# Tensor-engine split fp16 products: term order and the waits on high and low halves across the GRU, attention and gated-state matmuls

A Trainium2 kernel in raw Bass, reviewed for correctness before it was run.

## The reference

~~~python
import numpy as np
import jax
import jax.numpy as jnp
def _softmax(x, axis=-1):
    return jax.nn.softmax(x, axis=axis)
def _gelu(x):
    return jax.nn.gelu(x, approximate=True)
def _silu(x):
    return jax.nn.silu(x)
def _sigmoid(x):
    return jax.nn.sigmoid(x)
def _layernorm(x, axis=-1, eps=1e-05):
    m = jnp.mean(x, axis=axis, keepdims=True)
    v = jnp.var(x, axis=axis, keepdims=True)
    return (x - m) / jnp.sqrt(v + eps)
def _scatter_add(tgt, idx, src, axis=0):
    return tgt.at[idx].add(src)
def _segment_sum(src, seg, n):
    return jax.ops.segment_sum(src, seg, n)
kernel_name = 'mk_rec_standalone_d1_rec_r8_4cb43b'
def setup_inputs(seed: int=0):
    np.random.seed(seed)
    _w = jnp.asarray
    def _rec_inputs():
        import jax
        import jax.numpy as jnp
        _rk = jax.random.key(seed)
        r_inputs = -0.000207405 + 0.999984 * jax.random.normal(jax.random.fold_in(_rk, 1), (2048, 51, 128), jnp.float32)
        return r_inputs
    r_inputs = _rec_inputs()
    def _L0_rec_setup():
        import jax, jax.numpy as jnp
        import numpy as np
        B, T, D, U = (512, 50, 128, 128)
        ATT_H1, ATT_H2 = (128, 64)
        DH1, DH2 = (256, 128)
        BN_EPS = 0.001
        LEAKY = 0.0003
        def _gru(x_seq, W, Ur, b):
            Xp = jnp.einsum('btd,dk->btk', x_seq, W) + b[0]
            h0 = jnp.zeros((x_seq.shape[0], Ur.shape[0]), x_seq.dtype)
            def step(h, xp):
                hp = h @ Ur + b[1]
                xz, xr, xh = jnp.split(xp, 3, axis=-1)
                hz, hr, hh = jnp.split(hp, 3, axis=-1)
                z = jax.nn.sigmoid(xz + hz)
                r = jax.nn.sigmoid(xr + hr)
                hc = jnp.tanh(xh + r * hh)
                hn = z * h + (1.0 - z) * hc
                return (hn, hn)
            _, hs = jax.lax.scan(step, h0, jnp.swapaxes(Xp, 0, 1))
            return jnp.swapaxes(hs, 0, 1)
        key = jax.random.key(seed)
        ks = iter(jax.random.split(key, 40))
        n = lambda shape, s=0.05: jax.random.normal(next(ks), shape, dtype=jnp.float32) * s
        DI = U + D
        return {'inputs': n((B, T + 1, D), 1.0), 'gru_W': n((D, 3 * U)), 'gru_U': n((U, 3 * U)), 'gru_b': n((2, 3 * U)), 'att_W1': n((4 * U, ATT_H1)), 'att_b1': n((ATT_H1,)), 'att_W2': n((ATT_H1, ATT_H2)), 'att_b2': n((ATT_H2,)), 'att_W3': n((ATT_H2, 1)), 'att_b3': n((1,)), 'au_Wu': n((U, U)), 'au_bu': n((U,)), 'au_Uu': n((U, U)), 'au_Wr': n((U, U)), 'au_br': n((U,)), 'au_Ur': n((U, U)), 'au_Wc': n((U, U)), 'au_bc': n((U,)), 'au_Uc': n((U, U)), 'bn_gamma': jnp.ones((DI,), jnp.float32), 'bn_beta': jnp.zeros((DI,), jnp.float32), 'bn_mean': jnp.zeros((DI,), jnp.float32), 'bn_var': jnp.ones((DI,), jnp.float32), 'd_W1': n((DI, DH1)), 'd_b1': n((DH1,)), 'd_W2': n((DH1, DH2)), 'd_b2': n((DH2,)), 'f_W': n((DH2, 1)), 'f_b': n((1,))}
    _L0_rec_all = _L0_rec_setup()
    _L0_rec_in = {k: v for k, v in _L0_rec_all.items() if k in ('gru_W', 'gru_U', 'gru_b', 'att_W1', 'att_b1', 'att_W2', 'att_b2', 'att_W3', 'att_b3', 'au_Wu', 'au_bu', 'au_Uu', 'au_Wr', 'au_br', 'au_Ur', 'au_Wc', 'au_bc', 'au_Uc', 'bn_gamma', 'bn_beta', 'bn_mean', 'bn_var', 'd_W1', 'd_b1', 'd_W2', 'd_b2', 'f_W', 'f_b')}
    del _L0_rec_all
    return {'r_inputs': r_inputs, 'L0_rec_gru_W': _L0_rec_in['gru_W'], 'L0_rec_gru_U': _L0_rec_in['gru_U'], 'L0_rec_gru_b': _L0_rec_in['gru_b'], 'L0_rec_att_W1': _L0_rec_in['att_W1'], 'L0_rec_att_b1': _L0_rec_in['att_b1'], 'L0_rec_att_W2': _L0_rec_in['att_W2'], 'L0_rec_att_b2': _L0_rec_in['att_b2'], 'L0_rec_att_W3': _L0_rec_in['att_W3'], 'L0_rec_att_b3': _L0_rec_in['att_b3'], 'L0_rec_au_Wu': _L0_rec_in['au_Wu'], 'L0_rec_au_bu': _L0_rec_in['au_bu'], 'L0_rec_au_Uu': _L0_rec_in['au_Uu'], 'L0_rec_au_Wr': _L0_rec_in['au_Wr'], 'L0_rec_au_br': _L0_rec_in['au_br'], 'L0_rec_au_Ur': _L0_rec_in['au_Ur'], 'L0_rec_au_Wc': _L0_rec_in['au_Wc'], 'L0_rec_au_bc': _L0_rec_in['au_bc'], 'L0_rec_au_Uc': _L0_rec_in['au_Uc'], 'L0_rec_bn_gamma': _L0_rec_in['bn_gamma'], 'L0_rec_bn_beta': _L0_rec_in['bn_beta'], 'L0_rec_bn_mean': _L0_rec_in['bn_mean'], 'L0_rec_bn_var': _L0_rec_in['bn_var'], 'L0_rec_d_W1': _L0_rec_in['d_W1'], 'L0_rec_d_b1': _L0_rec_in['d_b1'], 'L0_rec_d_W2': _L0_rec_in['d_W2'], 'L0_rec_d_b2': _L0_rec_in['d_b2'], 'L0_rec_f_W': _L0_rec_in['f_W'], 'L0_rec_f_b': _L0_rec_in['f_b']}
def reference(r_inputs, L0_rec_gru_W, L0_rec_gru_U, L0_rec_gru_b, L0_rec_att_W1, L0_rec_att_b1, L0_rec_att_W2, L0_rec_att_b2, L0_rec_att_W3, L0_rec_att_b3, L0_rec_au_Wu, L0_rec_au_bu, L0_rec_au_Uu, L0_rec_au_Wr, L0_rec_au_br, L0_rec_au_Ur, L0_rec_au_Wc, L0_rec_au_bc, L0_rec_au_Uc, L0_rec_bn_gamma, L0_rec_bn_beta, L0_rec_bn_mean, L0_rec_bn_var, L0_rec_d_W1, L0_rec_d_b1, L0_rec_d_W2, L0_rec_d_b2, L0_rec_f_W, L0_rec_f_b):
    import jax
    import jax.numpy as jnp
    def _L0_rec_ref(inputs, gru_W, gru_U, gru_b, att_W1, att_b1, att_W2, att_b2, att_W3, att_b3, au_Wu, au_bu, au_Uu, au_Wr, au_br, au_Ur, au_Wc, au_bc, au_Uc, bn_gamma, bn_beta, bn_mean, bn_var, d_W1, d_b1, d_W2, d_b2, f_W, f_b):
        import jax, jax.numpy as jnp
        import numpy as np
        B, T, D, U = (512, 50, 128, 128)
        ATT_H1, ATT_H2 = (128, 64)
        DH1, DH2 = (256, 128)
        BN_EPS = 0.001
        LEAKY = 0.0003
        def _gru(x_seq, W, Ur, b):
            Xp = jnp.einsum('btd,dk->btk', x_seq, W) + b[0]
            h0 = jnp.zeros((x_seq.shape[0], Ur.shape[0]), x_seq.dtype)
            def step(h, xp):
                hp = h @ Ur + b[1]
                xz, xr, xh = jnp.split(xp, 3, axis=-1)
                hz, hr, hh = jnp.split(hp, 3, axis=-1)
                z = jax.nn.sigmoid(xz + hz)
                r = jax.nn.sigmoid(xr + hr)
                hc = jnp.tanh(xh + r * hh)
                hn = z * h + (1.0 - z) * hc
                return (hn, hn)
            _, hs = jax.lax.scan(step, h0, jnp.swapaxes(Xp, 0, 1))
            return jnp.swapaxes(hs, 0, 1)
        hist = inputs[:, :-1, :]
        news = inputs[:, -1, :]
        hs = _gru(hist, gru_W, gru_U, gru_b)
        news_b = jnp.broadcast_to(news[:, None, :], hs.shape)
        emb = jnp.concatenate([hs, news_b - hs, news_b, hs * news_b], axis=-1)
        a = jax.nn.relu(jnp.einsum('bti,ij->btj', emb, att_W1) + att_b1)
        a = jax.nn.relu(jnp.einsum('bti,ij->btj', a, att_W2) + att_b2)
        ats = jax.nn.sigmoid(jnp.einsum('bti,ij->btj', a, att_W3) + att_b3)
        xu = jnp.einsum('btd,dk->btk', hs, au_Wu) + au_bu
        xr = jnp.einsum('btd,dk->btk', hs, au_Wr) + au_br
        xc = jnp.einsum('btd,dk->btk', hs, au_Wc) + au_bc
        def au_step(h, xs):
            xu_t, xr_t, xc_t, at_t = xs
            u = jax.nn.sigmoid(xu_t + h @ au_Uu)
            r = jax.nn.sigmoid(xr_t + h @ au_Ur)
            c = jnp.tanh(xc_t + r * (h @ au_Uc))
            u_ = at_t * u
            hn = (1.0 - u_) * h + u_ * c
            return (hn, None)
        h0 = jnp.zeros_like(hs[:, 0, :])
        xs = (jnp.swapaxes(xu, 0, 1), jnp.swapaxes(xr, 0, 1), jnp.swapaxes(xc, 0, 1), jnp.swapaxes(ats, 0, 1))
        h_final, _ = jax.lax.scan(au_step, h0, xs)
        x = jnp.concatenate([h_final, news], axis=-1)
        x = (x - bn_mean) * jax.lax.rsqrt(bn_var + BN_EPS) * bn_gamma + bn_beta
        x = x @ d_W1 + d_b1
        x = jnp.where(x >= 0, x, LEAKY * x)
        x = x @ d_W2 + d_b2
        x = jnp.where(x >= 0, x, LEAKY * x)
        y = jax.nn.sigmoid(x @ f_W + f_b)
        return y
    y = _L0_rec_ref(r_inputs, L0_rec_gru_W, L0_rec_gru_U, L0_rec_gru_b, L0_rec_att_W1, L0_rec_att_b1, L0_rec_att_W2, L0_rec_att_b2, L0_rec_att_W3, L0_rec_att_b3, L0_rec_au_Wu, L0_rec_au_bu, L0_rec_au_Uu, L0_rec_au_Wr, L0_rec_au_br, L0_rec_au_Ur, L0_rec_au_Wc, L0_rec_au_bc, L0_rec_au_Uc, L0_rec_bn_gamma, L0_rec_bn_beta, L0_rec_bn_mean, L0_rec_bn_var, L0_rec_d_W1, L0_rec_d_b1, L0_rec_d_W2, L0_rec_d_b2, L0_rec_f_W, L0_rec_f_b)
    return y
_drawn_inputs = setup_inputs
def setup_inputs(seed=0):
    import zlib
    import numpy as np
    out = dict(_drawn_inputs(seed))
    spreads = {'L0_rec_bn_gamma': (1.0, 0.6),
     'L0_rec_bn_beta': (0.0, 0.8),
     'L0_rec_bn_mean': (0.0, 0.797),
     'L0_rec_bn_var': (1.0, 0.6)}
    factors = {'L0_rec_gru_W': 8.0,
     'L0_rec_gru_U': 8.0,
     'L0_rec_gru_b': 8.0,
     'L0_rec_att_W1': 8.0,
     'L0_rec_att_b1': 8.0,
     'L0_rec_att_W2': 8.0,
     'L0_rec_att_b2': 34.486,
     'L0_rec_att_W3': 8.0,
     'L0_rec_au_Wu': 8.0,
     'L0_rec_au_bu': 22.207,
     'L0_rec_au_Uu': 8.0,
     'L0_rec_au_Wr': 8.0,
     'L0_rec_au_br': 31.238,
     'L0_rec_au_Ur': 8.0,
     'L0_rec_au_Wc': 8.0,
     'L0_rec_au_bc': 8.0,
     'L0_rec_au_Uc': 8.0,
     'L0_rec_d_b1': 7.849,
     'L0_rec_d_b2': 8.0}
    for name, (base, spread) in spreads.items():
        noise = np.random.default_rng([zlib.crc32(name.encode()), seed]).standard_normal(out[name].shape)
        drawn = base * np.exp(spread * noise) if base else spread * noise
        out[name] = jnp.asarray(drawn.astype(out[name].dtype))
    for name, factor in factors.items():
        out[name] = (out[name] * factor).astype(out[name].dtype)
    return out
~~~

## The kernel before

This version passed the check below.

Parts that the change does not touch are left out, as marked.

~~~python
from contextlib import ExitStack
import concourse.bass as bass
from concourse import mybir
ALU = mybir.AluOpType
ACT = mybir.ActivationFunctionType
F32 = mybir.dt.float32
F16 = mybir.dt.float16
I32 = mybir.dt.int32
P = 128
H = P // 2
CH = 512
NC = 4
LEAKY = 0.0003
BN_EPS = 0.001
RSQRT_MAGIC = float(0x5F3759DF)
NEWTON = 4
B_XH, B_A1, B_HH, B_R, B_A2, B_GHH, B_Z, B_GXH = range(8)
B_SCORE, B_GR, B_GU = B_R, B_R, B_Z
B_PAIR = (B_XH, B_A2)
B_R0, B_Z0, B_XH0 = (B_R, B_A2), (B_Z, B_GHH), (B_XH, B_HH)
B_NEWS = (B_GXH, B_A1, B_XH, B_A2)
B_HC = B_GHH
# ... lines 23 to 25 left out
NW = 15
# ... lines 27 to 32 left out
PACK_GRU, N_GRU = columns([("W", 3 * P), ("b", 6)])
PACK_STATE, N_STATE = columns([("U", 3 * P)])
PACK_ATT, N_ATT = columns([("W1a", P), ("W1b", P), ("W1c", P), ("W1d", P), ("W2", H), ("w3_row", H), ("w3", 1),
                           ("b1", 1), ("b2", 1), ("b3", 1)])
PACK_REST, N_REST = columns([("gated", 6 * P), ("b_gated", 3), ("gamma", 2), ("beta", 2), ("mean", 2), ("var", 2),
                             ("D1", 4 * P), ("D2", 2 * P), ("F", 1), ("b_d1", 2), ("b_d2", 1), ("b_f", 1)])
def rec_kernel(nc, xs, pack_gru, pack_state, pack_att, pack_rest, out):
    T = xs.shape[0] - 1
    NB = xs.shape[2]
    assert NB == NC * CH and xs.shape[1] == P
    ITEMS = NC * T
    LAG = 10
    HIST = 3 * NC
    LOOP_LO = 4 * NC
    LOOP_HI = ITEMS - NC
    LAST = ITEMS + LAG + 1
    TILED = 5
    SCORED = TILED + NC
    FIRST_SCORED = SCORED - 1
    EARLY = LAG + NC
    LOW_DVE = 2
    WARM = 10
    SPLIT_X, SPLIT_G = LAG - 2, LAG + 2
# ... lines 56 to 70 left out
    LAST_SCORED = ITEMS - NC + SCORED - 2
    with ExitStack() as ctx:
        def sb(name, shape, dt=F32):
            return ctx.enter_context(nc.sbuf_tensor(name, shape, dt))
        def sem(name):
            return ctx.enter_context(nc.semaphore(name))
# ... lines 77 to 118 left out
        score_rows = nc.dram_tensor("score_rows", (NC, CH), F32, kind="Internal").ap()
# ... lines 120 to 129 left out
        ps = ctx.enter_context(nc.psum_tensor("ps", [P, 8, CH], F32))
# ... lines 131 to 172 left out
        def _(sp):
            def load_x(step, c):
                return sp.dma_start(x32[:, c, :], xs[step, :, c * CH:(c + 1) * CH])
            def load_news(c):
                sp.dma_start(news[:, c, :], xs[T, :, c * CH:(c + 1) * CH]).then_inc(news_landed[c], 16)
# ... lines 178 to 185 left out
            def load_step(step, c):
                sp.wait_ge(xlo_ready, 4 * step + (c - 3))
                load_x(step, c).then_inc(x_landed[c], 16)
            def spread_scores(scored, used, stored):
                sp.wait_ge(s_ready, scored)
                if used is not None:
                    sp.wait_ge(gus_ready, used)
                sp.dma_start(score_rows[:, :], s_rows[0:P:P // NC, :]).then_inc(rows_stored, 16)
# ... lines 194 to 204 left out
            for c in range(NC):
                load_step(3, c)
                if c == 2:
                    spread_scores(NC, None, 16)
            with sp.Fori(4, T) as step:
                for c in range(NC):
# ... lines 211 to 219 left out
        def _(pool):
            g = nc.gpsimd
            g.memset(hn_hi[:, 0, :], 0.0).then_inc(warm, 1)
            g.memset(ones[:, :], 1.0).then_inc(zeroed, 1)
            g.memset(g32[:, :, :], 0.0).then_inc(zeroed, 1)
# ... lines 225 to 230 left out
            def state_news_low(item, count):
                k = item % 2
                pool.wait_ge(hnhi_ready, count)
                g.tensor_tensor(hn_lo[:, k, :], hn[:, k, :], hn_hi[:, k, :], ALU.subtract).then_inc(hnlo_ready, 1)
            def state_low(item, count):
                c = item % NC
                pool.wait_ge(hhi_ready, count)
                g.tensor_tensor(h_lo[:, item % HIST, :], h32[:, c, :], h_hi[:, item % HIST, :], ALU.subtract).then_inc(hlo_ready, 1)
            def input_low(item, count):
                c = item % NC
                pool.wait_ge(xhi_ready, count)
                g.tensor_tensor(x_lo[:, c, :], x32[:, c, :], x_hi[:, c, :], ALU.subtract).then_inc(xlo_ready, 1)
            def split_state():
                hi = w_hi[:, U_Z:U_Z + 3, :].rearrange("p k m -> p (k m)")
                lo = w_lo[:, U_Z:U_Z + 3, :].rearrange("p k m -> p (k m)")
                pool.wait_ge(state_landed, 16)
                g.tensor_copy(hi, p_state[:, :]).then_inc(state_half, 1)
                pool.wait_ge(state_half, 1)
                g.tensor_tensor(lo, p_state[:, :], hi, ALU.subtract).then_inc(state_split, 1)
            def early(low):
                if low + 2 >= NC:
# ... lines 252 to 258 left out
            def gated_share(item, count, step_count):
                pool.wait_ge(gu_ready, count)
                pool.wait_ge(score_landed, 4 * step_count)
                g.tensor_tensor(gus[:, item % 2, :], gu[:, item % 2, :], score[:, item % NC, :], ALU.mult).then_inc(gus_ready, 1)
            pool.wait_ge(xlo_ready, LOW_DVE)
            for c in range(LOW_DVE, NC):
                input_low(c, c + 1)
            split_state()
            def slot(s0, off):
                low = off + (s0 if isinstance(s0, int) else LOOP_LO)
                def at(lag):
                    return s0 + (off - lag + 1)
                def landed(lag):
                    return 4 * (s0 + (off - lag - (low - lag) % NC)) + 16
                if has(low - LAG - 4) and has(low - LAG - 4 + NC):
                    c = (low - LAG - 4) % NC
                    pool.wait_ge(ghi_ready, at(LAG + 4))
                    g.tensor_tensor(g_lo[:, c, :], g32[:, c, :], g_hi[:, c, :], ALU.subtract).then_inc(glo_ready, 1)
                if has(low - 1):
                    state_news(low - 1, at(1))
# ... lines 279 to 294 left out
            for s in range(EARLY, LOOP_LO):
                slot(s - s % NC, s % NC)
            with pool.Fori(LOOP_LO, LOOP_HI, HIST) as s0:
                for off in range(HIST):
                    slot(s0, off)
            for s in range(LOOP_HI, LAST):
                slot(s - s % NC, s % NC)
        @block.scalar
        def _(act):
# ... lines 304 to 307 left out
            def reset_first(c):
                act.wait_ge(r_pe, c + 1)
                a.activation(r[:, c % 2, :], ps[:, B_R0[c % 2], :], ACT.Sigmoid, bias=b_zr[:, 1:2]).then_inc(r_ready, 1)
            def candidate_first(c):
# ... lines 312 to 317 left out
            def state_high(item, count):
                act.wait_ge(h_ready, count)
                a.activation(h_hi[:, item % HIST, :], h32[:, item % NC, :], ACT.Copy).then_inc(hhi_ready, 1)
            def state_news_high(item, count):
                act.wait_ge(hn_ready, count)
                a.activation(hn_hi[:, item % 2, :], hn[:, item % 2, :], ACT.Copy).then_inc(hnhi_ready, 1)
            def relu_1_high(item, count):
                act.wait_ge(a1p_ready, count)
# ... lines 326 to 330 left out
            def input_high(item, landed, freed):
                c = item % NC
                act.wait_ge(x_landed[c], landed)
                if freed is not None:
                    act.wait_ge(z_pe, freed)
                a.activation(x_hi[:, c, :], x32[:, c, :], ACT.Copy).then_inc(xhi_ready, 1)
            def first_high(c):
                input_high(c, 16, None)
            def second_high(c):
                input_high(NC + c, 32, c + 1)
            def split_gated_high(k):
                act.wait_ge(rest_landed, 16)
                hi = w_hi[:, GW_U + 3 * k:GW_U + 3 * k + 3, :].rearrange("p k m -> p (k m)")
                a.activation(hi, p_rest[:, PACK_REST["gated"]][:, 3 * k * P:(3 * k + 3) * P], ACT.Copy).then_inc(gated_half, 1)
            first_high(0)
            first_high(1)
# ... lines 347 to 372 left out
            news_part(2)
            act.wait_ge(a1_pe, 1)
            state_news_high(2, 3)
            second_high(2)
# ... lines 377 to 382 left out
            def score_rows_of(count, stored):
                act.wait_ge(score_pe, count)
                if stored is not None:
                    act.wait_ge(rows_stored, stored)
                a.activation(s_rows[:, :], ps[:, B_SCORE, :], ACT.Sigmoid,
                             bias=p_att[:, PACK_ATT["b3"]]).then_inc(s_ready, NC)
            def early(low):
                if score_of(low - 1):
                    score_rows_of(scored(low - 1), None)
                if pairs_of(low - 1):
                    relu_2(0, paired(low - 1))
                    high_2(0, paired(low - 1))
                if has(low - LAG - 1):
                    act.wait_ge(gxh_pe, low - LAG)
                    a.activation(ps[:, B_GXH, :], ps[:, B_GXH, :], ACT.Tanh, bias=b_gated[:, 2:3]).then_inc(gc_ready, 1)
                act.wait_ge(r_pe, low + 1)
                a.activation(r[:, low % 2, :], ps[:, B_R, :], ACT.Sigmoid, bias=b_zr[:, 1:2]).then_inc(r_ready, 1)
                state_high(low - 1, low)
                if pairs_of(low - 1):
                    relu_2(1, paired(low - 1))
                    high_2(1, paired(low - 1))
                if has(low - LAG):
                    act.wait_ge(gu_pe, low - LAG + 1)
                    a.activation(gu[:, (low - LAG) % 2, :], ps[:, B_GU, :], ACT.Sigmoid, bias=b_gated[:, 0:1]).then_inc(gu_ready, 1)
                if low == NC:
                    news_part(3)
                    act.wait_ge(a1_pe, 2)
                    state_news_high(3, 4)
                    relu_1_high(1, 2)
# ... lines 412 to 420 left out
                if has(low - LAG - 3):
                    act.wait_ge(g_ready, low - LAG - 2)
                    a.activation(g_hi[:, (low - LAG - 3) % NC, :], g32[:, (low - LAG - 3) % NC, :], ACT.Copy).then_inc(ghi_ready, 1)
                input_high(low + 3, 16 * ((low + 3) // NC + 1), low)
                if low == SPLIT_X:
# ... lines 426 to 428 left out
            def slot(s0, off):
                low = off + (s0 if isinstance(s0, int) else LOOP_LO)
                def at(lag):
                    return s0 + (off - lag + 1)
                def late(lag):
                    return s0 + (off - lag + 1 - NC)
                if score_of(low - 1):
                    score_rows_of(scored(s0 + (off - 1)), 4 * scored(s0 + (off - 1)) - 16)
# ... lines 437 to 446 left out
                if has(low - 1):
                    state_high((low - 1) % HIST, at(1))
                if pairs_of(low - 1):
                    relu_2(1, paired(s0 + (off - 1)))
                    high_2(1, paired(s0 + (off - 1)))
                if has(low):
                    act.wait_ge(r_pe, at(0))
                    a.activation(r[:, low % 2, :], ps[:, B_R, :], ACT.Sigmoid, bias=b_zr[:, 1:2]).then_inc(r_ready, 1)
                if has(low - 2):
                    relu_1_high(low - 2, at(2))
                if has(low - 1):
                    state_news_high(low - 1, at(1))
                if has(low - LAG):
                    act.wait_ge(gu_pe, at(LAG))
                    a.activation(gu[:, (low - LAG) % 2, :], ps[:, B_GU, :], ACT.Sigmoid, bias=b_gated[:, 0:1]).then_inc(gu_ready, 1)
                if has(low + 3):
                    input_high(low + 3, 4 * (s0 + (off + 3 - (low + 3) % NC)) + 16, at(1))
# ... lines 464 to 467 left out
                if has(low - LAG - 3) and has(low - LAG - 3 + NC):
                    c = (low - LAG - 3) % NC
                    act.wait_ge(g_ready, at(LAG + 3))
                    a.activation(g_hi[:, c, :], g32[:, c, :], ACT.Copy).then_inc(ghi_ready, 1)
                if has(low - LAG):
                    act.wait_ge(gr_pe, late(LAG))
# ... lines 474 to 479 left out
            for s in range(EARLY, LOOP_LO):
                slot(s - s % NC, s % NC)
            with act.Fori(LOOP_LO, LOOP_HI, HIST) as s0:
                for off in range(HIST):
                    slot(s0, off)
            b_d1, b_d2 = p_rest[:, PACK_REST["b_d1"]], p_rest[:, PACK_REST["b_d2"]]
# ... lines 486 to 507 left out
        def _(dve):
            v = nc.vector
            def split(lo, src, half, ready):
                n = src.shape[1] // P
                hi_part = w_hi[:, lo:lo + n, :].rearrange("p k m -> p (k m)")
                lo_part = w_lo[:, lo:lo + n, :].rearrange("p k m -> p (k m)")
                v.tensor_copy(hi_part, src).then_inc(half, 1)
                dve.wait_ge(half, 1)
                v.tensor_tensor(lo_part, src, hi_part, ALU.subtract).then_inc(ready, 1)
            def split_gated_low(k):
                hi = w_hi[:, GW_U + 3 * k:GW_U + 3 * k + 3, :].rearrange("p k m -> p (k m)")
                lo = w_lo[:, GW_U + 3 * k:GW_U + 3 * k + 3, :].rearrange("p k m -> p (k m)")
                dve.wait_ge(gated_half, k + 1)
                v.tensor_tensor(lo, p_rest[:, PACK_REST["gated"]][:, 3 * k * P:(3 * k + 3) * P], hi, ALU.subtract).then_inc(gated_split, 1)
            def prepare_att_terms():
                w3, w3_row = p_att[:, PACK_ATT["w3"]], p_att[:, PACK_ATT["w3_row"]]
# ... lines 524 to 527 left out
                v.scalar_tensor_tensor(out=w3_abs[:, :], in0=w3_row, scalar=-1.0, in1=w3_row,
                                       op0=ALU.mult, op1=ALU.max).then_inc(prep, 1)
                v.tensor_scalar(w3_col[:, 0:1], w3, 0.0, None, ALU.is_gt).then_inc(prep, 1)
                v.tensor_scalar(w3_col[:, 1:2], w3, 0.0, None, ALU.is_lt).then_inc(prep, 1)
                v.scalar_tensor_tensor(out=w3_col[:, 3:4], in0=w3, scalar=-1.0, in1=w3,
                                       op0=ALU.mult, op1=ALU.max).then_inc(prep, 1)
            def prepare_att_blocks():
# ... lines 535 to 540 left out
                dve.wait_ge(prep, 12)
                v.tensor_scalar(w3_pair[0:H, 0:H // 2], ones[0:H, 0:H // 2], w3_col[0:H, 2:3], None, ALU.mult).then_inc(prep, 1)
                v.tensor_scalar(w3_pair[H:P, H // 2:H], ones[H:P, 0:H // 2], w3_col[H:P, 2:3], None, ALU.mult).then_inc(prep, 1)
            def split_att():
                split(A_HS, w_att[:, :, :].rearrange("p k m -> p (k m)"), att_half, att_split)
            def low_2(p, count):
                dve.wait_ge(a2hi_ready[p], count)
                v.tensor_tensor(a2_lo[:, p, :], ps[:, B_PAIR[p], :], a2_hi[:, p, :], ALU.subtract).then_inc(a2lo_ready[p], NC)
            def attention_1_news(item, count):
                dve.wait_ge(a1_pe, count)
                v.tensor_tensor(ps[:, att_bank(item), :], c_news[:, item % NC, :], ps[:, att_bank(item), :], ALU.add).then_inc(a1p_ready, 1)
            def attention_1_low(item, count):
# ... lines 553 to 567 left out
            def bn_guess():
                v.tensor_scalar(var, p_rest[:, PACK_REST["var"]], BN_EPS, None, ALU.add).then_inc(bn_ready, 1)
                dve.wait_ge(bn_ready, 1)
                v.tensor_scalar(u.bitcast(I32), var.bitcast(I32), 1, None, ALU.logical_shift_right).then_inc(bn_ready, 1)
                dve.wait_ge(bn_ready, 2)
                v.tensor_scalar(root.bitcast(I32), u.bitcast(I32), -1, RSQRT_MAGIC, ALU.mult, ALU.add).then_inc(bn_ready, 1)
# ... lines 574 to 593 left out
            def early(low):
                k = low % 2
                if pairs_of(low - 1):
                    low_2(0, paired(low - 1))
                dve.wait_ge(hh_pe, low - NC + 1)
                dve.wait_ge(r_ready, low + 1)
                v.scalar_tensor_tensor(out=t[:, k, :], in0=ps[:, B_HH, :], scalar=b_hs,
                                       in1=r[:, k, :], op0=ALU.add, op1=ALU.mult).then_inc(t1_ready, NC + 1 if low == NC else 1)
                if has(low - LAG - 1):
# ... lines 603 to 631 left out
            def slot(s0, off):
                low = off + (s0 if isinstance(s0, int) else LOOP_LO)
                def at(lag):
                    return s0 + (off - lag + 1)
                def late(lag):
                    return s0 + (off - lag + 1 - NC)
                if pairs_of(low - 1):
                    low_2(0, paired(s0 + (off - 1)))
# ... lines 640 to 645 left out
                if has(low):
                    k = low % 2
                    dve.wait_ge(hh_pe, late(0))
                    dve.wait_ge(r_ready, at(0))
                    v.scalar_tensor_tensor(out=t[:, k, :], in0=ps[:, B_HH, :], scalar=b_hs,
                                           in1=r[:, k, :], op0=ALU.add, op1=ALU.mult).then_inc(t1_ready, 1)
                if has(low - LAG - 1):
# ... lines 653 to 682 left out
            dve.wait_ge(b_ready, 1)
            v.tensor_scalar(b_keep[:, :], b_zr[:, 0:1], -1.0, None, ALU.mult).then_inc(b_ready, 1)
            for c in range(LOW_DVE):
                dve.wait_ge(xhi_ready, c + 1)
                v.tensor_tensor(x_lo[:, c, :], x32[:, c, :], x_hi[:, c, :], ALU.subtract).then_inc(xlo_ready, 1)
            dve.wait_ge(zeroed, 2)
            def candidate_first(c):
# ... lines 690 to 713 left out
            for s in range(EARLY, LOOP_LO):
                slot(s - s % NC, s % NC)
            with dve.Fori(LOOP_LO, LOOP_HI, HIST) as s0:
                for off in range(HIST):
                    slot(s0, off)
            for s in range(LOOP_HI, LAST):
                slot(s - s % NC, s % NC)
                if s == LOOP_HI:
                    dve.wait_ge(rest_landed, 16)
                    bn_guess()
                    bn_newton(0)
                if s == LOOP_HI + 1:
                    bn_newton(1)
                    bn_newton(2)
                if s == LOOP_HI + 2:
                    bn_newton(3)
                    bn_fold()
                if s == LOOP_HI + 3:
                    bn_news()
                if s >= ITEMS + LAG - 3:
                    c = s - (ITEMS + LAG - 3)
                    if c == 0:
                        dve.wait_ge(bn_ready, 4 * NEWTON + 7)
                    dve.wait_ge(g_ready, ITEMS - NC + c + 1)
                    v.tensor_scalar(g_bn[:, c, :], g32[:, c, :], bn_t[:, 4, 0:1], bn_t[:, 5, 0:1],
                                    ALU.mult, ALU.add).then_inc(gbn_ready, 1)
            def head_1(c):
                for k in range(2):
                    dve.wait_ge(y1p_ready, 2 * c + k + 1)
                    if c >= 2:
                        dve.wait_ge(d2_pe, c - 1)
                    v.scalar_tensor_tensor(out=y1[:, c % 2, k, :], in0=y1p[:, c % 2, k, :], scalar=LEAKY,
                                           in1=y1p[:, c % 2, k, :], op0=ALU.mult, op1=ALU.max).then_inc(y1_ready, 1)
            def head_2(c):
                dve.wait_ge(y2p_ready, c + 1)
                v.scalar_tensor_tensor(out=y2[:, c % 2, :], in0=y2p[:, c % 2, :], scalar=LEAKY,
                                       in1=y2p[:, c % 2, :], op0=ALU.mult, op1=ALU.max).then_inc(y2_ready, 1)
            for c in range(NC + 1):
                if c < NC:
                    head_1(c)
                if c >= 1:
                    head_2(c - 1)
        @block.tensor
        def _(pe):
            m = nc.tensor
            def split_product(bank, w, hi, lo, start, stop):
                m.matmul(ps[:, bank, :], w_hi[:, w, :], hi, start=start, stop=False)
                m.matmul(ps[:, bank, :], w_hi[:, w, :], lo, start=False, stop=False)
                return m.matmul(ps[:, bank, :], w_lo[:, w, :], hi, start=False, stop=stop)
            def news_part(c):
                pe.wait_ge(news_landed[c], 16)
                if c == 0:
                    pe.wait_ge(prep, 1)
                if c >= 2:
                    pe.wait_ge(t2_ready, 3)
                    pe.wait_ge(r_ready, 4)
                m.matmul(ps[:, B_NEWS[c], :], w1_news[:, :], news[:, c, :], start=True, stop=True).then_inc(news_pe, 1)
            def attention_1(item, count):
                c, k, bank = item % HIST, item % 2, att_bank(item)
                pe.wait_ge(hlo_ready, count)
                split_product(bank, A_HS, h_hi[:, c, :], h_lo[:, c, :], start=True, stop=False)
                pe.wait_ge(hnlo_ready, count)
                split_product(bank, A_HN, hn_hi[:, k, :], hn_lo[:, k, :], start=False, stop=True).then_inc(a1_pe, 1)
            def candidate_state(item, count):
                pe.wait_ge(hlo_ready, count)
                return split_product(B_HH, U_H, h_hi[:, item % HIST, :], h_lo[:, item % HIST, :], start=True, stop=True).then_inc(hh_pe, 1)
            pe.wait_ge(warm, 1)
            for _ in range(WARM):
                m.matmul(ps[:, B_A1, :], hn_hi[:, 0, 0:P], hn_hi[:, 0, :], start=True, stop=True)
            pe.wait_ge(gru_split, 1)
            for c in range(NC):
                x = (x_hi[:, c, :], x_lo[:, c, :])
                if c == 0:
                    pe.wait_ge(xhi_ready, 1)
                    m.matmul(ps[:, B_R0[0], :], w_hi[:, W_R, :], x[0], start=True, stop=False)
                    m.matmul(ps[:, B_R0[0], :], w_lo[:, W_R, :], x[0], start=False, stop=False)
                    pe.wait_ge(xlo_ready, 1)
                    m.matmul(ps[:, B_R0[0], :], w_hi[:, W_R, :], x[1], start=False, stop=True).then_inc(r_pe, 1)
                else:
                    pe.wait_ge(xlo_ready, c + 1)
                    if c >= 2:
                        pe.wait_ge(r_ready, c - 1)
                    split_product(B_R0[c % 2], W_R, *x, start=True, stop=True).then_inc(r_pe, 1)
                if c >= 2:
                    pe.wait_ge(t2_ready, c - 1)
                split_product(B_XH0[c % 2], W_H, *x, start=True, stop=True).then_inc(xh_pe, 1)
                if c >= 2:
                    pe.wait_ge(h_ready, c - 1)
                split_product(B_Z0[c % 2], W_Z, *x, start=True, stop=True).then_inc(z_pe, 1)
            for c in range(NC):
                news_part(c)
            pe.wait_ge(att_split, 1)
            pe.wait_ge(c_ready, 1)
            attention_1(0, 1)
            pe.wait_ge(state_split, 1)
            pe.wait_ge(t2_ready, NC)
            candidate_state(0, 1)
            def scores(count):
                for p in range(2):
                    pe.wait_ge(a2lo_ready[p], count)
                for part in (a2_hi, a2_lo):
                    for p in range(2):
                        done = m.matmul(ps[p * H:(p + 1) * H, B_SCORE, :], w3_pair[:, :], part[:, p, :],
                                        start=part is a2_hi, stop=part is a2_lo)
                done.then_inc(score_pe, NC)
            def attention_2(p):
                done = None
                for w, a1 in ((w_hi, a1_hi), (w_lo, a1_hi), (w_hi, a1_lo)):
                    for k in range(2):
                        done = m.matmul(ps[k * H:(k + 1) * H, B_PAIR[p], :], w[:, A_2, 0:H], a1[:, 2 * p + k, :],
                                        start=w is w_hi and a1 is a1_hi, stop=a1 is a1_lo)
                done.then_inc(a2_pe[p], NC)
            def early(low):
                x = (x_hi[:, low % NC, :], x_lo[:, low % NC, :])
                h = (h_hi[:, (low - NC) % HIST, :], h_lo[:, (low - NC) % HIST, :])
                hg = (h_hi[:, (low - LAG) % HIST, :], h_lo[:, (low - LAG) % HIST, :])
                pe.wait_ge(r_ready, low)
                if score_of(low - 1):
                    pe.wait_ge(s_ready, scored(low - 1))
                pe.wait_ge(xlo_ready, low + 1)
                split_product(B_R, W_R, *x, start=True, stop=False)
                pe.wait_ge(hlo_ready, low - NC + 1)
                split_product(B_R, U_R, *h, start=False, stop=True).then_inc(r_pe, 1)
                if low == NC:
                    pe.wait_ge(c_ready, 2)
                    attention_1(1, 2)
                else:
                    item = low - 2
                    pe.wait_ge(a1lo_ready, item - 1 if item < 2 * NC else item)
                    attention_1(item, item + 1)
                if has(low - LAG):
                    if low == LAG:
                        pe.wait_ge(gated_split, 1)
                    pe.wait_ge(e_ready, low)
                    split_product(B_GU, GW_U, *hg, start=True, stop=True).then_inc(gu_pe, 1)
                if low == NC:
                    pe.wait_ge(c_ready, 3)
                if pairs_of(low - 1):
                    pe.wait_ge(a2lo_ready[0], paired(low - 1))
                pe.wait_ge(t2_ready, low)
                split_product(B_XH, W_H, *x, start=True, stop=True).then_inc(xh_pe, 1)
                if has(low - LAG):
                    if low == LAG:
                        pe.wait_ge(a1lo_ready, 2 * NC - 1)
                    else:
                        pe.wait_ge(g_ready, low - LAG)
                    split_product(B_GXH, GW_C, *hg, start=True, stop=True).then_inc(gxh_pe, 1)
                    pe.wait_ge(gu_ready, low - LAG + 1)
                elif low == NC:
                    pe.wait_ge(h_ready, NC)
                else:
                    pe.wait_ge(e_ready, low)
                split_product(B_Z, W_Z, *x, start=True, stop=False)
                split_product(B_Z, U_Z, *h, start=False, stop=True).then_inc(z_pe, 1)
                if low == NC:
                    pe.wait_ge(a1lo_ready, 1)
                    attention_1(2, 3)
                pe.wait_ge(t1_ready, low + 1)
                candidate_state(low - NC + 1, low - NC + 2)
                if score_of(low):
                    scores(scored(low))
                if pairs_of(low):
                    pe.wait_ge(a1lo_ready, low - 1)
                    pe.wait_ge(t2_ready, low + 1)
                    attention_2(0)
                    if low == TILED:
                        pe.wait_ge(c_ready, NC)
                    else:
                        pe.wait_ge(a2lo_ready[1], paired(low - NC))
                    attention_2(1)
            def slot(s0, off):
                low = off + (s0 if isinstance(s0, int) else LOOP_LO)
                def at(lag):
                    return s0 + (off - lag + 1)
                def late(lag):
                    return s0 + (off - lag + 1 - NC)
                def parts(hi, lo, n, lag):
                    k = (low - lag) % n
                    return hi[:, k, :], lo[:, k, :]
                gru = has(low)
                gated = has(low - LAG)
                x, h = parts(x_hi, x_lo, NC, 0), parts(h_hi, h_lo, HIST, NC)
                hg, gg = parts(h_hi, h_lo, HIST, LAG), parts(g_hi, g_lo, NC, LAG)
                if has(low - 2):
                    pe.wait_ge(a1lo_ready, at(3))
                    attention_1(low - 2, at(2))
                if gru:
                    if low > EARLY:
                        pe.wait_ge(gr_ready, late(LAG + 1))
                    else:
                        pe.wait_ge(r_ready, at(1))
                    if score_of(low - 1):
                        pe.wait_ge(s_ready, scored(s0 + (off - 1)))
                    pe.wait_ge(xlo_ready, at(0))
                    split_product(B_R, W_R, *x, start=True, stop=False)
                    pe.wait_ge(hlo_ready, at(NC))
                    split_product(B_R, U_R, *h, start=False, stop=True).then_inc(r_pe, 1)
                if gated:
                    if low == EARLY:
                        pe.wait_ge(gated_split, 2)
                    if has(low - 1):
                        pe.wait_ge(h_ready, at(1))
                    else:
                        pe.wait_ge(gu_ready, at(LAG + 1))
                    split_product(B_GU, GW_U, *hg, start=True, stop=False)
                    pe.wait_ge(glo_ready, at(LAG + NC))
                    split_product(B_GU, GU_U, *gg, start=False, stop=True).then_inc(gu_pe, 1)
                if gru:
                    if pairs_of(low - 1):
                        pe.wait_ge(a2lo_ready[0], paired(s0 + (off - 1)))
                    split_product(B_XH, W_H, *x, start=True, stop=True).then_inc(xh_pe, 1)
                if gated:
                    if gru:
                        pe.wait_ge(r_ready, at(0))
                    else:
                        pe.wait_ge(gr_ready, late(LAG + 1))
                        if score_of(low - 1):
                            pe.wait_ge(s_ready, scored(s0 + (off - 1)))
                    split_product(B_GR, GW_R, *hg, start=True, stop=False)
                    split_product(B_GR, GU_R, *gg, start=False, stop=True).then_inc(gr_pe, 1)
                    if low > EARLY:
                        pe.wait_ge(gt1_ready, late(LAG + 1))
                    split_product(B_GHH, GU_C, *gg, start=True, stop=True).then_inc(ghh_pe, 1)
                if gru:
                    if gated:
                        pe.wait_ge(gu_ready, at(LAG))
                    else:
                        pe.wait_ge(h_ready, at(1))
                    split_product(B_Z, W_Z, *x, start=True, stop=False)
                    split_product(B_Z, U_Z, *h, start=False, stop=True).then_inc(z_pe, 1)
                if low in (ITEMS + 3, ITEMS + 5):
                    head_1_news(0, (low - ITEMS - 3) // 2)
                if gated:
                    pe.wait_ge(g_ready, at(LAG + 1))
                    split_product(B_GXH, GW_C, *hg, start=True, stop=True).then_inc(gxh_pe, 1)
                if score_of(low):
                    if gated:
                        pe.wait_ge(gr_ready, late(LAG))
                    elif gru:
                        pe.wait_ge(r_ready, at(0))
                    scores(scored(s0 + off))
                if pairs_of(low):
                    pe.wait_ge(a1lo_ready, at(2))
                    if has(low):
                        pe.wait_ge(t2_ready, at(0))
                    attention_2(0)
                    pe.wait_ge(a2lo_ready[1], paired(s0 + (off - NC)))
                    attention_2(1)
                if has(low + 1):
                    pe.wait_ge(t1_ready, at(0))
                    candidate_state(low - NC + 1, at(NC - 1))
            for s in range(NC, EARLY):
                early(s)
            for s in range(EARLY, LOOP_LO):
                slot(s - s % NC, s % NC)
            with pe.Fori(LOOP_LO, LOOP_HI, HIST) as s0:
                for off in range(HIST):
                    slot(s0, off)
            def head_1_news(c, k):
# ... lines 973 to 986 left out
                else:
                    pe.wait_ge(y1p_ready, k + 1)
                m.matmul(ps[:, B_D1[c][k], :], dw1[:, 1, k * P:(k + 1) * P], news_bn[:, c, :], start=True, stop=False)
            def head_1_state(c):
                pe.wait_ge(gbn_ready, c + 1)
                for k in range(2):
                    m.matmul(ps[:, B_D1[c][k], :], dw1[:, 0, k * P:(k + 1) * P], g_bn[:, c, :],
                             start=False, stop=True).then_inc(d1_pe, 1)
            def head_2(c):
                if c == 0:
# ... lines 997 to 999 left out
                else:
                    pe.wait_ge(y2p_ready, c - 1)
                bank = B_D2[c % 2]
                pe.wait_ge(y1_ready, 2 * c + 2)
                m.matmul(ps[:, bank, :], dw2[:, 0, :], y1[:, c % 2, 0, :], start=True, stop=False)
                m.matmul(ps[:, bank, :], dw2[:, 1, :], y1[:, c % 2, 1, :], start=False, stop=True).then_inc(d2_pe, 1)
            def head_out(c):
                if c < 2:
# ... lines 1008 to 1025 left out
def kernel(**inputs):
# ... lines 1027 to 1031 left out
    def column(v):
        return v.reshape(-1, P).T
    def row(v):
        return np.broadcast_to(v.reshape(1, -1), (P, v.size))
    def twice(v):
        return np.concatenate([v.reshape(H, 1)] * 2)
    def pack(parts, n):
        out = np.ascontiguousarray(np.concatenate(parts, axis=1))
        assert out.shape == (P, n)
        return out
    w1 = w["att_W1"]
    arrays = {
# ... lines 1044 to 1053 left out
    }
    nc = bacc.Bacc("TRN2", target_bir_lowering=False, num_devices=1)
    feed, args = {}, []
    for name, value in arrays.items():
        feed[f"in_{name}"] = value
        args.append(nc.dram_tensor(f"in_{name}", value.shape, mybir.dt.from_np(value.dtype), kind="ExternalInput").ap())
    out = nc.dram_tensor("out_y", (1, x.shape[0]), F32, kind="ExternalOutput").ap()
    rec_kernel(nc, *args, out)
    result = run_bass_kernel_spmd(nc, [feed], core_ids=[0])
    return result.results[0]["out_y"].reshape(x.shape[0], 1)
~~~

## The change

Each fp32 product is built from three fp16 matmuls: high by high, low weight by high, and high weight by low. The change puts the two terms that need only the high half first. It makes the tensor engine wait for the low half just before the last term, through a `low_half` argument. The products that start a dependency chain now begin once ScalarE has written the high half, so the GpSimd subtraction overlaps with two matmuls.

~~~diff
--- before.py
+++ after.py
@@ -755,12 +755,14 @@
                     head_2(c - 1)
         @block.tensor
         def _(pe):
             m = nc.tensor
-            def split_product(bank, w, hi, lo, start, stop):
+            def split_product(bank, w, hi, lo, start, stop, low_half=None):
                 m.matmul(ps[:, bank, :], w_hi[:, w, :], hi, start=start, stop=False)
-                m.matmul(ps[:, bank, :], w_hi[:, w, :], lo, start=False, stop=False)
-                return m.matmul(ps[:, bank, :], w_lo[:, w, :], hi, start=False, stop=stop)
+                m.matmul(ps[:, bank, :], w_lo[:, w, :], hi, start=False, stop=False)
+                if low_half is not None:
+                    pe.wait_ge(*low_half)
+                return m.matmul(ps[:, bank, :], w_hi[:, w, :], lo, start=False, stop=stop)
             def news_part(c):
                 pe.wait_ge(news_landed[c], 16)
                 if c == 0:
                     pe.wait_ge(prep, 1)
@@ -769,15 +771,16 @@
                     pe.wait_ge(r_ready, 4)
                 m.matmul(ps[:, B_NEWS[c], :], w1_news[:, :], news[:, c, :], start=True, stop=True).then_inc(news_pe, 1)
             def attention_1(item, count):
                 c, k, bank = item % HIST, item % 2, att_bank(item)
-                pe.wait_ge(hlo_ready, count)
-                split_product(bank, A_HS, h_hi[:, c, :], h_lo[:, c, :], start=True, stop=False)
-                pe.wait_ge(hnlo_ready, count)
-                split_product(bank, A_HN, hn_hi[:, k, :], hn_lo[:, k, :], start=False, stop=True).then_inc(a1_pe, 1)
+                pe.wait_ge(hhi_ready, count)
+                split_product(bank, A_HS, h_hi[:, c, :], h_lo[:, c, :], start=True, stop=False, low_half=(hlo_ready, count))
+                pe.wait_ge(hnhi_ready, count)
+                split_product(bank, A_HN, hn_hi[:, k, :], hn_lo[:, k, :], start=False, stop=True, low_half=(hnlo_ready, count)).then_inc(a1_pe, 1)
             def candidate_state(item, count):
-                pe.wait_ge(hlo_ready, count)
-                return split_product(B_HH, U_H, h_hi[:, item % HIST, :], h_lo[:, item % HIST, :], start=True, stop=True).then_inc(hh_pe, 1)
+                pe.wait_ge(hhi_ready, count)
+                return split_product(B_HH, U_H, h_hi[:, item % HIST, :], h_lo[:, item % HIST, :], start=True, stop=True,
+                                     low_half=(hlo_ready, count)).then_inc(hh_pe, 1)
             pe.wait_ge(warm, 1)
             for _ in range(WARM):
                 m.matmul(ps[:, B_A1, :], hn_hi[:, 0, 0:P], hn_hi[:, 0, :], start=True, stop=True)
             pe.wait_ge(gru_split, 1)
@@ -829,12 +832,12 @@
                 hg = (h_hi[:, (low - LAG) % HIST, :], h_lo[:, (low - LAG) % HIST, :])
                 pe.wait_ge(r_ready, low)
                 if score_of(low - 1):
                     pe.wait_ge(s_ready, scored(low - 1))
-                pe.wait_ge(xlo_ready, low + 1)
-                split_product(B_R, W_R, *x, start=True, stop=False)
-                pe.wait_ge(hlo_ready, low - NC + 1)
-                split_product(B_R, U_R, *h, start=False, stop=True).then_inc(r_pe, 1)
+                pe.wait_ge(xhi_ready, low + 1)
+                split_product(B_R, W_R, *x, start=True, stop=False, low_half=(xlo_ready, low + 1))
+                pe.wait_ge(hhi_ready, low - NC + 1)
+                split_product(B_R, U_R, *h, start=False, stop=True, low_half=(hlo_ready, low - NC + 1)).then_inc(r_pe, 1)
                 if low == NC:
                     pe.wait_ge(c_ready, 2)
                     attention_1(1, 2)
                 else:
@@ -903,22 +906,22 @@
                     else:
                         pe.wait_ge(r_ready, at(1))
                     if score_of(low - 1):
                         pe.wait_ge(s_ready, scored(s0 + (off - 1)))
-                    pe.wait_ge(xlo_ready, at(0))
-                    split_product(B_R, W_R, *x, start=True, stop=False)
-                    pe.wait_ge(hlo_ready, at(NC))
-                    split_product(B_R, U_R, *h, start=False, stop=True).then_inc(r_pe, 1)
+                    pe.wait_ge(xhi_ready, at(0))
+                    split_product(B_R, W_R, *x, start=True, stop=False, low_half=(xlo_ready, at(0)))
+                    pe.wait_ge(hhi_ready, at(NC))
+                    split_product(B_R, U_R, *h, start=False, stop=True, low_half=(hlo_ready, at(NC))).then_inc(r_pe, 1)
                 if gated:
                     if low == EARLY:
                         pe.wait_ge(gated_split, 2)
                     if has(low - 1):
                         pe.wait_ge(h_ready, at(1))
                     else:
                         pe.wait_ge(gu_ready, at(LAG + 1))
                     split_product(B_GU, GW_U, *hg, start=True, stop=False)
-                    pe.wait_ge(glo_ready, at(LAG + NC))
-                    split_product(B_GU, GU_U, *gg, start=False, stop=True).then_inc(gu_pe, 1)
+                    pe.wait_ge(ghi_ready, at(LAG + NC))
+                    split_product(B_GU, GU_U, *gg, start=False, stop=True, low_half=(glo_ready, at(LAG + NC))).then_inc(gu_pe, 1)
                 if gru:
                     if pairs_of(low - 1):
                         pe.wait_ge(a2lo_ready[0], paired(s0 + (off - 1)))
                     split_product(B_XH, W_H, *x, start=True, stop=True).then_inc(xh_pe, 1)
~~~

## The check

The check is the build for the chip, then a run in the instruction-level simulator with its race detector on. The run must end, and the outputs must be finite and agree with the reference within bounds. The ways it can end:

A. it passes
B. a data race: two accesses to the same memory (SBUF, PSUM or DRAM) that nothing orders, a PSUM bank conflict among them
C. a semaphore race: a wait that different increments can meet, or an increment or clear that is not ordered with a wait and can change what the wait sees
D. deadlock or hang: instructions wait on each other for ever, whether the build finds the cycle, the simulator stops, or the run times out
E. NaN or inf turns up in an output or on the way
F. wrong values: finite, but they differ from the reference by more than the check allows
G. a read of memory that was never written or still holds another tile's data, or an access out of bounds
H. the build refuses the kernel: no space, an operand or instruction that the hardware rules do not allow, or a check of the builder such as low-precision accumulation
I. the chip stops the program with an error

## The review, before the run

The new waits only relax when PE starts. Each high half precedes its low half: for example, `state_low` does `pool.wait_ge(hhi_ready, count)` before incrementing `hlo_ready`. PE therefore waits for no event it did not already need, and a new deadlock would need a dependency that is not there. The danger is the opposite one: something the old low-half wait ordered by accident.

**Operand reads.** The first two matmuls read `w_hi`, `w_lo` and `hi`. The third reads `lo`, after `pe.wait_ge(*low_half)`.
- Later calls without `low_half` are still covered. W_H and W_Z follow the `xlo_ready` wait inside W_R. U_Z follows `hlo_ready` inside U_R. GU_R and GU_C follow `glo_ready` inside GU_U.
- `hg` is item low-10. Its low half is covered by the `hlo_ready` wait at(NC), or by attention waits in the tail.
- `w_lo` is guarded by `gru_split`, `att_split`, `state_split` and `gated_split`, all unchanged and ahead of the products.

**Counts.**
- `xhi_ready` is item+1: `first_high`, then `second_high` 0 to 2 give items 0 to 6, and `early(4)` adds item 7. at(0) is low+1.
- `hhi_ready` and `hnhi_ready` follow the counts that the GpSimd helpers wait on.
- For `ghi_ready`, at(LAG+NC) is low-13. The first use, at low=14, needs 1, supplied by ACT at low=13. The last, at low=209, needs 196, and ACT copies items 0 to 195.
- The visible increments of each high semaphore all come from ScalarE in program order, so no count mixes unordered increments.

**PSUM banks opened earlier.** This deserves the least trust, because a start matmul may now run before the low half exists.
- B_R: `early` waits `r_ready` ≥ low, and `s_ready` after a score. The slot waits `gr_ready` late(LAG+1), which is 1 at low=15, meaning the gated reset of slot 14 was read. GR itself was written after that slot's `r_ready`.
- Attention banks: the slot waits `a1lo_ready` at(3), so item low-3 has had its last read. In the ramp the waits fit two alternating banks: item 2 waits for count 1, item 3 for 2, and item 8 for 8. Items 0 and 1 wait `c_ready` 1 and 2 for the news banks.
- B_HH: `t1_ready` low+1 precedes `candidate_state`, so DVE has read the old value. The first use waits `t2_ready` NC.
- B_GU: GU_U continues a group whose opening wait is unchanged.

**Buffers reused in flight.** Every completion increment sits on the third matmul, after the low-half wait, so `r_pe`, `a1_pe`, `hh_pe` and `gu_pe` carry the same history as before.
- `hn_hi` is two deep. ACT rewrites item low-1 after `relu_1_high(low - 2, at(2))`, which needs `a1_pe` of item low-2, so item low-3 is finished. The ramp uses explicit `a1_pe` 1 and 2.
- `hn_lo` is rewritten only after that `hnhi_ready`.
- `x_hi` is rewritten after `z_pe`, and W_Z is the last reader of x.
- `h_hi` is twelve deep. Its last reader is GW_C ten slots on, and in the ramp ACT waits on `gxh_pe` before the overwrite.
- `g32` and `h32` reuse still passes through the low half, PE and a completion semaphore.

**Loop indices.** The loop covers 16 to 196 in steps of 12, fifteen whole trips. Ring positions modulo 12, 4 and 2 are stable. The register expressions in `low_half` repeat values already used, so register pressure should barely move.

**Numerics.** The same three terms accumulate in fp32 in another order. `start` is still on the first and `stop` on the last. The recurrence can amplify rounding, but the perturbation is of the size already present.

What remains is in lines not shown: an unseen second incrementer of a high semaphore, or an unseen reader of a bank.

A 90%, B 4%, C 1%, D 1%, E 0.5%, F 2%, G 0.5%, H 0.8%, I 0.2%

Forecast: A

## The result

The version passed the check. It also gave the right result on a Trainium2 chip.

## Which parts matter

Each of these was run through the same check:

- the change without its part at lines 773 to 779 (from `pe.wait_ge(hlo_ready, count)`) of the kernel before: passed the check
- the change without its part at lines 833 to 836 (from `pe.wait_ge(xlo_ready, low + 1)`) of the kernel before: passed the check
- the change without its part at lines 907 to 910 (from `pe.wait_ge(xlo_ready, at(0))`) of the kernel before: passed the check

## Why

The change holds because each product still waits for its low half before reading it, and because bank release did not depend on the removed ordering, which ran through the engine that subtracts.

**Low operand.** `split_product` now issues `w_hi` by `hi`, then `w_lo` by `hi`, then `pe.wait_ge(*low_half)`, then `w_hi` by `lo`. Moving the term and moving the wait belong together. With the old order and the wait before the last matmul, the middle matmul could have read `h_lo` or `x_lo` while it was being written (not run).

**Calls with no `low_half`.** These rely on an earlier wait in the same stream.
- In a slot, U_Z reads item low-4, and U_R has already waited for `hlo_ready` at(NC) = low-3, which covers it.
- GU_R and GU_C read the gated state of item low-14, and GU_U waits for `glo_ready` at(LAG+NC) = low-13.
- W_H and W_Z follow the W_R wait on `xlo_ready` at(0).

Dropping `low_half` from GU_U while keeping the high-half wait would have left GU_R and GU_C unguarded as well (not run). U_Z does not depend on the one in U_R alone: the preceding `candidate_state` has already waited for `hlo_ready` low-3.

**PSUM banks opened earlier.** The old low-half wait also carried whatever the subtracting engine had already observed. The new one carries ScalarE's history instead. GpSimd cannot touch PSUM, so it could have ordered a bank only through its own waits. The waits shown in its loop helpers are on ScalarE semaphores, plus `score_landed` from a DMA. Bank release therefore rests on explicit lines that did not change:
- B_R: `pe.wait_ge(gr_ready, late(LAG + 1))`, which is low-14. That is 1 at low=15, the gated reset of slot 14. After a score there is also the `s_ready` wait.
- B_HH: `pe.wait_ge(t1_ready, at(0))`, which VectorE increments after reading the bank.
- The attention bank: `pe.wait_ge(a1lo_ready, at(3))`, which covers item low-3.
- B_GU: GU_U continues a group whose opening wait did not move.

Had one of these been absent and implied only by a low-half wait, a start matmul could have overwritten a bank still being read (not run).

**Reuse of SBUF.** `r_pe`, `a1_pe`, `hh_pe` and `gu_pe` are incremented by the third matmul, which is now the one that reads `lo`. Their meaning is unchanged: all three reads are done. For example, `hn_hi` for item 2 replaces item 0 only after `act.wait_ge(a1_pe, 1)`. An increment on the second matmul would have released `hn_lo` one read too soon (not run).

**Progress.** A low half is produced only after its high half, as in `pool.wait_ge(hhi_ready, count)`. Each new high-half wait was thus already implied by the wait it replaces, so it cannot create a cycle.

**Numerics.** The same three terms accumulate in fp32. `start` stays on the first and `stop` on the last.

**What the runs settle.** The full change passed, and so did three versions, each without one part: attention and candidate state, the ramp's reset product, or the loop's reset product. So none of these three parts is needed for the others to be correct. The reordering alone and the GU_U part alone were not run. No timing is shown, so the intended overlap is not established. `att_bank` and several GpSimd and ScalarE lines are left out above. For those, the passing race check is the evidence, not reading.

## On a chip

The check's race detector looks for two engines meeting unordered on the same PSUM bank, but a simulator pass is not a run under the chip's timing. The Trainium skill's page "PSUM — Partial Sum Buffer" says such a meeting raises an error and can return wrong data. Here the version also gave the right result on a Trainium2 chip; how many runs that covers is not stated.

## The review in hindsight

The forecast was right. The deciding step was treating the danger as "something the old low-half wait ordered by accident" and then checking each bank opened earlier against its own explicit wait, with numbers such as `gr_ready` = 1 at low=15. Listing the calls that pass no `low_half` closed the other main risk.

One step is thinner than it reads: "ACT waits on `gxh_pe` before the overwrite". That wait is shown only in `early`; the slot's matching lines are left out above. The shown lines do close it. At slot low-1, ScalarE executes `act.wait_ge(gu_pe, at(LAG))` with value low-10, which is item low-11. In the tensor engine's order that comes after GW_C of item low-13, the item whose `h_hi` entry is replaced at slot low.

The review could also have said more simply what the banks stood to lose. Swapping a low-half wait for a high-half wait gives up the subtracting engine's history at that point, and since GpSimd cannot touch PSUM, that history concerns a bank only through GpSimd's own waits. Some of those waits are in lines left out, so the explicit bank waits still had to be checked.

## What to carry to other kernels

When a wait is moved later or replaced by a wait on an earlier stage, list what the old wait ordered besides its own operand, and find an explicit line for each bank and buffer. Then list the later instructions that relied on the old wait without one of their own. When terms of a sum are reordered, confirm that the completion increment still sits on the last instruction that reads the buffers.
